# A change to a kernel

A Trainium2 kernel in raw Bass. Each change is traced through the code before it is run; then its result is given, and at the end why.

## The inputs

From the reference program:

~~~python
kernel_name = 'mk_sandwich_d1_jaxref_r8_9dc564'
~~~

The reference program's inputs, by name, type and shape:

~~~text
L0_attn_x: float32 [8, 256, 128]
L0_attn_W_qkv: float32 [128, 384]
L0_attn_b_qkv: float32 [384]
L0_attn_W_out: float32 [128, 128]
L0_attn_b_out: float32 [128]
L0_attn_rel_bias: float32 [257, 16]
L0_ffn_w1_w: float32 [512, 128]
L0_ffn_w1_s: float32 [512]
L0_ffn_w2_w: float32 [512, 128]
L0_ffn_w2_s: float32 [512]
L0_ffn_h1_w: float32 [512, 512]
L0_ffn_h1_s: float32 [512]
L0_ffn_h2_w: float32 [512, 512]
L0_ffn_h2_s: float32 [512]
L0_ffn_w3_w: float32 [128, 512]
L0_ffn_w3_s: float32 [128]
~~~

## The kernel

This version passes the check below. Parts that the changes do not touch are left out, as marked.

~~~python
import concourse.bass as bass
from concourse import mybir
from contextlib import ExitStack
F32 = mybir.dt.float32
F32R = mybir.dt.float32r
I32 = mybir.dt.int32
AX = mybir.AxisListType
ALU = mybir.AluOpType
ACT = mybir.ActivationFunctionType
B, S, D = 8, 256, 128
H, DK = 16, 8
HID = 512
P = 128
EPS = 1e-5
TOK = B * S
NT = TOK // P
TPB = S // P
MAX_REL = 128
REL = 2 * MAX_REL + 1
WIN = P + S
EXT = WIN + P - 1
CH = 512
NCH = TOK // CH
TPC = CH // P
NK = HID // P
PAIRS = H // 2
GROUPS = H // 4
HALF = H // 2
PARTS = 4
KROWS = PARTS * DK
VC = DK + 1
# ... lines 32 to 34 left out
WCOLS = W3 + NK * D
WPIECE = 512
def windows(ap, start, step, count, width):
    return bass.AP(tensor=ap.tensor, offset=ap.offset + start, ap=[list(ap.ap[0]), [step, count], [1, width]])
def reverse(ap):
    n = ap.shape[-1]
    return bass.AP(tensor=ap.tensor, offset=ap.offset + n - 1, ap=[list(ap.ap[0]), [-1, n]])
# ... lines 42 to 47 stand in the diff
    with ctx:
        def sb(name, shape, dt=F32):
            return ctx.enter_context(nc.sbuf_tensor(name, shape, dt))
        def sem(name):
            return ctx.enter_context(nc.semaphore(name))
        ident = sb("ident", [P, P])
        identr = sb("identr", [P, P], F32R)
        wq_sb = sb("wq_sb", [P, D])
        wk_sb = sb("wk_sb", [P, D])
        wv_sb = sb("wv_sb", [P, D])
        wo_sb = sb("wo_sb", [P, D])
        bq_sb = sb("bq_sb", [P, 2])
        bv_bc = sb("bv_bc", [P, D])
# ... lines 61 to 77 stand in the diff
        k_rows = room[:, rows_at + 2 * HALF * S:rows_at + 4 * HALF * S].rearrange(
            "p (a h n) -> p a h n", a=2, h=HALF)
        g_parts = room[:, 0:2 * NK * TOK].rearrange("p (a k n) -> p a k n", a=2, k=NK)
        a1_parts = room[:, 2 * NK * TOK:2 * NK * (TOK + CH)].rearrange("p (a k n) -> p a k n", a=2, k=NK)
        vx = sb("vx", [P, NT, H, VC])
        v_near = sb("v_near", [P, 2, TPB, H, VC])
        big = sb("big", [P, NK * TOK])
        bias_max = big[:, 0:H * WIN].rearrange("p (h c) -> p h c", h=H)
        pad = sb("pad", [P, PADS])
        mx = sb("mx", [P, TPB, H])
        mrow = sb("mrow", [HALF, 2, S], F32R)
        ring = sb("ring", [P, PRING * 4 * S])
        probs = ring[:, :].rearrange("p (a k j n) -> p a k j n", a=PRING, k=2, j=2)
# ... lines 91 to 97 stand in the diff
        y_and_z = sb("y_and_z", [P, 2 * TPB * D])
        y = y_and_z[:, 0:TPB * D].rearrange("p (t d) -> p t d", t=TPB)
        z = y_and_z[:, TPB * D:2 * TPB * D].rearrange("p (t d) -> p t d", t=TPB)
        w_hi = sb("w_hi", [P, WCOLS], F32R)
        w_lo = big[:, 0:WCOLS]
        w_low_max = sb("w_low_max", [P, WCOLS // WPIECE])
        w_low_top = sb("w_low_top", [P, 1])
        w_low_any = sb("w_low_any", [1, 1])
        hs = sb("hs", [P, 4, NK])
        w3s_sb = sb("w3s_sb", [P, 1])
# ... lines 108 to 113 stand in the diff
        misc = ctx.enter_context(nc.psum_tensor("misc", [P, 512], F32))
# ... lines 115 to 134 stand in the diff
        xn_set = sem("xn_set")
        xnT_ready = sem("xnT_ready")
        xT_set = sem("xT_set")
        q_ready = sem("q_ready")
        k_ready = sem("k_ready")
        v_ready = sem("v_ready")
        qk_f_set = sem("qk_f_set")
# ... lines 142 to 148 stand in the diff
        ms_read = sem("ms_read")
        mT_ready = sem("mT_ready")
        mrow_set = sem("mrow_set")
        st_ready = sem("st_ready")
        exp_done = sem("exp_done")
# ... lines 154 to 194 left out
        out_done = sem("out_done")
        block = ctx.enter_context(nc.Block())
        def layer_parts(c, i, k):
            if i == 0:
# ... lines 199 to 206 stand in the diff
        PIECES_AT = ((), (0, 1), (), (2,), (3, 4), (5,), (6, 7), (8, 9, 10))
        @block.sync
# ... lines 209 to 254 stand in the diff
                if ahead:
                    sp.wait_ge(st_ready, b * PAIRS + PAIRS // 2)
                    load_rows(b + 2, par, 0)
                if more:
                    load_mrow(b + 1, 1 - par, 0)
                if ahead:
                    sp.wait_ge(st_ready, b * PAIRS + PAIRS)
                    load_rows(b + 2, par, 1)
            with sp.Fori(0, (B - 2) // 2) as i:
                batch(i * 2, 0)
                batch(i * 2 + 1, 1)
# ... lines 266 to 272 stand in the diff
                sp.dma_start(w_lo[:, at:at + src.shape[-1]], src).then_inc(ffn_w_in[i], 16)
            with sp.Fori(0, NCH) as c:
                sp.wait_ge(out_set, c + 1)
                sp.dma_start(ov[:, bass.ds(c * TPC, TPC), :], xs[:, bass.ds(c * TPC, TPC), :]).then_inc(out_done, 16)
            sp.wait_ge(out_done, NCH * 16)
        @block.gpsimd
# ... lines 279 to 300 stand in the diff
                                      vx[:, bass.ds(b * TPB, TPB), :, :]).then_inc(v_near_set, 1)
            keep_near(0, 0)
            keep_near(1, 1)
            def batch(b, par):
                pool.wait_ge(pv_ready, b * GROUPS + GROUPS)
                keep_near(b + 2, par)
                inv_std(b * 2 + NCH + 1, TPB)
                inv_std(b * 2 + NCH + 2, TPB)
            with pool.Fori(0, (B - 2) // 2) as i:
                batch(i * 2, 0)
                batch(i * 2 + 1, 1)
            for b in (B - 2, B - 1):
                inv_std(b * 2 + NCH + 1, TPB)
                inv_std(b * 2 + NCH + 2, TPB)
            with pool.Fori(0, NCH) as c:
                for k in range(0, NK, 2):
                    pool.wait_ge(g_hi_set, c * NK + (k + 1))
                    tok = bass.ds(c * CH, CH)
                    nc.gpsimd.tensor_tensor(g_parts[:, 1, k, tok], act_f[:, 0, k, :],
                                            g_parts[:, 0, k, tok].bitcast(F32), ALU.subtract).then_inc(g_lo_pool, 1)
            with pool.Fori(0, NCH) as c:
                inv_std(c + NCH + 2 * B + 1, TPC)
# ... lines 323 to 381 stand in the diff
                    hold(ms_ready, b * (2 * PAIRS) + (2 * s + it + 1))
                    for k in range(2):
                        h = 2 * s + k
                        col = P - it * P
                        last = nc.vector.tensor_tensor_reduce(
                            out=ms[it][:, k, :], in0=ms[it][:, k, :], in1=reverse(bias_max[:, h, WIN - S - col:WIN - col]), scale=1.0,
                            scalar=-3.4e38, op0=ALU.add, op1=ALU.max, accum_out=mx[:, it, h:h + 1])
                    last.then_inc(ms_read, 1)
            base = 2 * NCH
            def weigh(b, it):
                dve.wait_ge(o_ready, b * TPB + it + 1)
                heads = misc[:, :].rearrange("p (h c) -> p h c", h=H)
                n = b * 6 + base + 1 + it
                nc.vector.reciprocal(rsum[:, :], heads[:, :, DK]).then_inc(dve_order, 1)
                dve.wait_ge(dve_order, n)
                nc.vector.tensor_tensor(
# ... lines 398 to 403 stand in the diff
                                        bo_bc[:, :].rearrange("p (o d) -> p o d", o=1).broadcast_to((P, TPB, D)),
                                        ALU.add).then_inc(y_read, 1)
                hold(y_read, b + 1)
                moments(lambda t: y[:, t, :], TPB, b * 6 + base + 2)
            def residual(b, tile):
                dve.wait_ge(rstd_set, b * 2 + NCH + 1)
                for t in range(TPB):
                    last = normalize(y[:, t, :], y[:, t, :], t)
                last.then_inc(y_norm, 1)
                dve.wait_ge(y_norm, b + 1)
                xb = xs[:, bass.ds(b * TPB, TPB), :] if not isinstance(b, int) else xs[:, TPB * b:TPB * b + TPB, :]
                nc.vector.tensor_tensor(xb, xb, y[:, :, :], ALU.add).then_inc(x1_set, 1)
                hold(x1_set, b + 1)
                moments(lambda t: xs[:, bass.ds(b * TPB + t, 1), :].rearrange("p o d -> p (o d)"), TPB,
                        b * 6 + base + 4)
            def second_norm(b):
# ... lines 420 to 422 left out
                for t in range(TPB):
                    last = normalize(z[:, t, :], xs[:, bass.ds(b * TPB + t, 1), :].rearrange("p o d -> p (o d)"), t)
                last.then_inc(z_set, 1)
            def z_low(b):
                dve.wait_ge(z_hi_set, b + 1)
                tok = bass.ds(b * S, S)
                nc.vector.tensor_tensor(z_parts[:, 1, tok], misc[:, 0:S], z_parts[:, 0, tok].bitcast(F32),
                                        ALU.subtract).then_inc(z_lo_set, 1)
            def weights_low(piece):
                cols = slice(piece * WPIECE, (piece + 1) * WPIECE)
                dve.wait_ge(w_hi_set, piece + 1)
                nc.vector.tensor_tensor(w_lo[:, cols], w_lo[:, cols], w_hi[:, cols].bitcast(F32),
                                        ALU.subtract).then_inc(w_lo_set, 1)
# ... lines 436 to 440 left out
            def batch(b, par, post=True, more=True):
# ... lines 442 to 459 left out
            with dve.Fori(0, (B - 2) // 2) as i:
# ... lines 461 to 466 left out
            weigh(B - 1, 1)
            attn_moments(B - 1)
            residual(B - 1, None)
            second_norm(B - 1)
# ... lines 471 to 477 stand in the diff
                    tok = bass.ds(c * CH, CH)
                    nc.vector.tensor_tensor(g_parts[:, 1, k, tok], act_f[:, 0, k, :],
                                            g_parts[:, 0, k, tok].bitcast(F32), ALU.subtract).then_inc(g_lo_dve, 1)
                for k in range(NK):
# ... lines 482 to 487 left out
                    nc.vector.scalar_tensor_tensor(
                        out=act_f[:, 0, k, :], in0=bank[2 * k + 1], scalar=hs[:, 1, k:k + 1],
                        in1=gate[:, k % 2, :], op0=ALU.mult, op1=ALU.mult).then_inc(gate_set, 1)
# ... lines 491 to 494 left out
            with dve.Fori(1, NCH) as c:
                gates(c)
            base3 = base + 6 * B
            def layer_low(c, i):
                for k in range(NK):
                    dve.wait_ge((a1_hi_set, a2_hi_set)[i], c * NK + (k + 1))
                    hi, lo = layer_parts(c, i, k)
                    nc.vector.tensor_tensor(lo, act_f[:, i, k, :], hi.bitcast(F32),
                                            ALU.subtract).then_inc((a1_lo_set, a2_lo_set)[i], 1)
            def last_norm(c):
                dve.wait_ge(y3_set, c + 1)
                moments(lambda t: xn[:, t, :], TPC, c * 2 + base3)
                dve.wait_ge(rstd_set, c + (NCH + 2 * B + 1))
                for t in range(TPC):
                    last = normalize(xn[:, t, :], xn[:, t, :], t)
                last.then_inc(y3_norm, 1)
                dve.wait_ge(y3_norm, c + 1)
                xc = xs[:, bass.ds(c * TPC, TPC), :]
                nc.vector.tensor_tensor(xc, xc, xn[:, :, :], ALU.add).then_inc(out_set, 1)
            layer_low(0, 0)
            layer_low(0, 1)
            with dve.Fori(1, NCH) as c:
                layer_low(c, 0)
                layer_low(c, 1)
                last_norm(c - 1)
# ... lines 520 to 541 stand in the diff
                    act.wait_ge(mrow_in[half], b * 16)
                nc.scalar.mul(mrow[:, half, :], misc[0:HALF, 0:S], -1.0).then_inc(mrow_set, 1)
            def probabilities(b, s, first=False):
                act.wait_ge(st_ready, b * PAIRS + (s + 1))
                if not (first and s < PRING):
                    act.wait_ge(pv_ready, b * GROUPS + ((s - PRING) // 2 + 1))
                nc.scalar.activation(probs[:, s % PRING, :, :, :].rearrange("p k j n -> p (k j n)"),
                                     st[s % 2][:, :, :].rearrange("p k n -> p (k n)"), ACT.Exp).then_inc(exp_done, 1)
            def keep_weighted(b, par, g):
                act.wait_ge(pv_ready, b * GROUPS + (g + 1))
                nc.scalar.copy(oT[:, par, g, :], pv[:, 0:S]).then_inc(oT_set, 1)
            def keep_onT(b):
                act.wait_ge(onT_ready, b + 1)
                nc.scalar.copy(onT[:, :], misc[:, 0:S]).then_inc(onT_set, 1)
            def keep_zT(b):
                act.wait_ge(zT_ready, b + 1)
                nc.scalar.copy(z_parts[:, 0, bass.ds(b * S, S)], misc[:, 0:S]).then_inc(z_hi_set, 1)
            def weights_high(piece):
                act.wait_ge(ffn_w_in[matrix_of(piece)], 16)
                cols = slice(piece * WPIECE, (piece + 1) * WPIECE)
                nc.scalar.copy(w_hi[:, cols], w_lo[:, cols]).then_inc(w_hi_set, 1)
            minus_max(0, 0)
            def batch(b, par, first=False, more=True):
                for s in range(PAIRS):
                    if s == 1:
                        minus_max(b, 1)
                    if s == 4 and not first:
                        keep_onT(b - 1)
                    if s == 6 and more:
# ... lines 571 to 577 left out
                    if s == 0 and not first:
                        keep_weighted(b - 1, 1 - par, GROUPS - 1)
                    if s >= 2 and s % 2 == 0:
                        keep_weighted(b, par, s // 2 - 1)
            batch(0, 0, first=True)
            with act.Fori(0, (B - 2) // 2) as i:
                batch(i * 2 + 1, 1)
                batch(i * 2 + 2, 0)
            batch(B - 1, 1, more=False)
# ... lines 587 to 593 stand in the diff
                    nc.scalar.copy(g_parts[:, 0, k, bass.ds(c * CH, CH)], act_f[:, 0, k, :]).then_inc(g_hi_set, 1)
                for k in range(NK):
                    act.wait_ge(up_ready, c * NK + (k + 1))
                    if not (first and k < 2):
                        act.wait_ge(gate_set, c * NK + (k - 1))
                    nc.scalar.activation(gate[:, k % 2, :], bank[2 * k], ACT.Silu,
                                         scale=hs[:, 0, k:k + 1]).then_inc(silu_done, 1)
# ... lines 601 to 604 left out
            with act.Fori(1, NCH) as c:
                gates(c)
            def layer(c, i, first=False):
                ready, done, hi_set, lo_set = ((a1_ready, a1_set, a1_hi_set, a1_lo_set),
                                               (a2_ready, a2_set, a2_hi_set, a2_lo_set))[i]
                for k in range(NK):
                    act.wait_ge(ready, c * NK + (k + 1))
                    if not first:
                        act.wait_ge(lo_set, c * NK + (k - NK + 1))
                    nc.scalar.activation(act_f[:, i, k, :], bank[HBANK[i][k]], ACT.Gelu,
                                         scale=hs[:, 2 + i, k:k + 1]).then_inc(done, 1)
                    act.wait_ge(done, c * NK + (k + 1))
                    nc.scalar.copy(layer_parts(c, i, k)[0], act_f[:, i, k, :]).then_inc(hi_set, 1)
            def keep_y3T(c):
                act.wait_ge(y3_ready, c + 1)
                nc.scalar.mul(y3T[:, :], bank[7], w3s_sb[:, 0:1]).then_inc(y3T_set, 1)
            def keep_y3(c, first=False):
# ... lines 622 to 624 left out
                nc.scalar.copy(xn[:, :, :].rearrange("p t d -> p (t d)"), bank[7]).then_inc(y3_set, 1)
# ... lines 626 to 633 left out
            with act.Fori(2, NCH) as c:
                layer(c, 0)
                keep_y3T(c - 1)
                layer(c, 1)
                keep_y3(c - 1)
            keep_y3T(NCH - 1)
            keep_y3(NCH - 1)
# ... lines 641 to 668 stand in the diff
            def max_scores(b, par, s, first=False):
                if s % (PAIRS // 2) == 0:
                    pe.wait_ge(rows_in[s // (PAIRS // 2)][par], b * (ROW_DMAS * 8) + ROW_DMAS * (16 - 8 * par))
                for it in range(TPB):
                    if not (first and s == 0):
                        pe.wait_ge(ms_read, b * (2 * PAIRS) + (2 * s + it - 1))
                    for k in range(2):
                        h = 2 * s + k
                        last = mm(ms[it][:, k, :], rows(q_rows, par, h, 0)[:, it * P:(it + 1) * P],
                                  rows(k_rows, par, h, 0), start=True, stop=True)
                    last.then_inc(ms_ready, 1)
            def maxima_T(b, half):
                pe.wait_ge(ms_read, b * (2 * PAIRS) + PAIRS * (half + 1))
                for it in range(TPB):
                    last = mm(misc[0:HALF, it * P:(it + 1) * P], mx[:, it, half * HALF:(half + 1) * HALF],
                              ident[:, :], start=True, stop=True)
                last.then_inc(mT_ready, 1)
            def scores(b, par, s, first=False):
                if s % (PAIRS // 2) == 0:
# ... lines 688 to 700 stand in the diff
                pe.wait_ge(exp_done, b * PAIRS + (2 * g + 2))
                if g == 0:
                    pe.wait_ge(v_near_set, b + 1)
                if not (first and g == 0):
                    pe.wait_ge(oT_set, b * GROUPS + g)
                for j, jt in enumerate((1, 0)):
                    for r in range(4):
                        h = 4 * g + r
                        last = mm(pv[32 * r:32 * r + VC, 0:S], v_near[:, par, jt, h, :],
                                  probs[:, (2 * g + r // 2) % PRING, r % 2, j, :], start=(j == 0), stop=(j == 1))
                last.then_inc(pv_ready, 1)
            def back(b, par, it):
                if it == 0:
                    pe.wait_ge(oT_set, b * GROUPS + GROUPS)
                else:
                    pe.wait_ge(on_set, b * TPB + it)
                for g in range(GROUPS):
                    last = nc.tensor.transpose(misc[:, g * P:(g + 1) * P], oT[:, par, g, it * P:(it + 1) * P],
                                               ident[:, :])
                last.then_inc(o_ready, 1)
            def heads_T(b):
                pe.wait_ge(on_set, b * TPB + TPB)
                for it in range(TPB):
                    last = nc.tensor.transpose(misc[:, it * P:(it + 1) * P], on[:, it, :], ident[:, :])
                last.then_inc(onT_ready, 1)
            def project(b):
                pe.wait_ge(onT_set, b + 1)
                for it in range(TPB):
                    last = mm(misc[:, it * P:(it + 1) * P], onT[:, it * P:(it + 1) * P], wo_sb[:, :],
                              start=True, stop=True)
                last.then_inc(y_ready, 1)
            def norm_T(b):
                pe.wait_ge(z_set, b + 1)
                for it in range(TPB):
                    last = nc.tensor.transpose(misc[:, it * P:(it + 1) * P], z[:, it, :], ident[:, :])
                last.then_inc(zT_ready, 1)
            pe.wait_ge(qk_f_set, 2 * NCH)
            pe.wait_ge(v_set, NCH)
            for s in range(PAIRS):
# ... lines 740 to 747 stand in the diff
                    if more:
                        max_scores(b + 1, 1 - par, s)
                    if s == 1:
                        if not more:
# ... lines 752 to 754 left out
                        else:
                            pe.wait_ge(oT_set, b * GROUPS)
# ... lines 757 to 763 left out
                    scores(b, par, s, first)
                    if s == 0 and not first:
                        weighted(b - 1, 1 - par, GROUPS - 1)
                    if s >= 2 and s % 2 == 0:
                        weighted(b, par, s // 2 - 1, first)
                    if s == 1 and not first:
                        pe.wait_ge(mrow_set, b * 2 + 2)
                        back(b - 1, 1 - par, 0)
                    if s == 2 and not first:
                        back(b - 1, 1 - par, 1)
# ... lines 774 to 784 left out
            with pe.Fori(0, (B - 2) // 2) as i:
# ... lines 786 to 788 left out
            weighted(B - 1, 1, GROUPS - 1)
# ... lines 790 to 798 left out
            mm(bank[0][0:1, 0:P], w_low_top[:, :], ident[:, :], start=True, stop=True).then_inc(w_low_row, 1)
            def product(o, weight, x, exact, first=True, last=True):
                hi, lo = x
                w = w_hi[:, weight]
                mm(o, w, hi, start=first, stop=False)
                done = mm(o, w, lo, start=False, stop=last and exact)
                if not exact:
                    mm(o, w_lo[:, weight], hi.bitcast(F32), start=False, stop=False)
                    done = mm(o, w_lo[:, weight], lo.bitcast(F32), start=False, stop=last)
                return done
            def columns(at, j, k, width):
                return slice(at + j * width + k * P, at + j * width + (k + 1) * P)
            def gates(c, exact, first=False):
                zc = [z_parts[:, a, bass.ds(c * CH, CH)] for a in range(2)]
                for k in range(NK):
                    if not first:
                        pe.wait_ge(gate_set, c * NK + (k - NK + 1))
                    product(bank[2 * k], columns(W1, 0, k, HID), zc, exact)
                    product(bank[2 * k + 1], columns(W2, 0, k, HID), zc, exact).then_inc(up_ready, 1)
            def layer1(c, exact, first=False):
                for k in range(NK):
# ... lines 820 to 824 left out
                    for j in range(NK):
                        last = product(bank[HBANK[0][k]], columns(W_H1, j, k, HID), layer_parts(c, 1, j), exact,
                                       first=(j == 0), last=(j == NK - 1))
                    last.then_inc(a1_ready, 1)
            def layer2(c, exact, first=False):
                for k in range(NK):
                    if not first and k < 3:
                        pe.wait_ge(a2_set, c * NK + (k - NK + 1))
                    for j in range(NK):
                        if k == 0:
                            pe.wait_ge(a1_lo_set, c * NK + (j + 1))
                        last = product(bank[HBANK[1][k]], columns(W_H2, j, k, HID), layer_parts(c, 0, j), exact,
                                       first=(j == 0), last=(j == NK - 1))
                    last.then_inc(a2_ready, 1)
            def layer3(c, exact, first=False):
                if not first:
                    pe.wait_ge(y3_set, c)
                for j in range(NK):
                    pe.wait_ge(a2_lo_set, c * NK + (j + 1))
                    last = product(bank[7], columns(W3, j, 0, D), layer_parts(c, 1, j), exact,
                                       first=(j == 0), last=(j == NK - 1))
                last.then_inc(y3_ready, 1)
            def tokens_back(c):
                pe.wait_ge(y3T_set, c + 1)
                for t in range(TPC):
                    last = nc.tensor.transpose(bank[7][:, t * P:(t + 1) * P], y3T[:, t * P:(t + 1) * P], ident[:, :])
                last.then_inc(y3_back, 1)
            def ffn(exact):
                gates(0, exact, first=True)
                with pe.Fori(1, NCH) as c:
# ... lines 855 to 865 left out
                with pe.Fori(2, NCH) as c:
# ... lines 867 to 874 left out
            pe.wait_ge(oT_set, B * GROUPS)
# ... lines 876 to 884 left out
def kernel(**inputs):
    import numpy as np
    import concourse.bacc as bacc
    from concourse.bass_utils import run_bass_kernel_spmd
    a = {k.removeprefix("L0_"): np.asarray(v) for k, v in inputs.items()}
    w = a["attn_W_qkv"]
    bqkv = a["attn_b_qkv"]
# ... lines 892 to 903 stand in the diff
        "h1": weights(a["ffn_h1_w"]), "h1s": tiles(a["ffn_h1_s"]),
        "h2": weights(a["ffn_h2_w"]), "h2s": tiles(a["ffn_h2_s"]),
        "w3": weights(a["ffn_w3_w"]), "w3s": col(a["ffn_w3_s"]),
        "ident_in": np.eye(P, dtype=np.float32),
# ... lines 908 to 910 left out
    args = [nc.dram_tensor(k, v.shape, mybir.dt.from_np(v.dtype), kind="ExternalInput").ap() for k, v in arrays.items()]
    out = nc.dram_tensor("out", (TOK, D), F32, kind="ExternalOutput").ap()
    build(nc, *args, out)
    r = run_bass_kernel_spmd(nc, [arrays], core_ids=[0])
    return r.results[0]["out"].reshape(B, S, D)
~~~

## The check

Each version is built for the chip and then run in the instruction-level simulator with its race detector on. The run must end, and the outputs must be finite and agree with the reference within bounds. A version can fail by a data race, a semaphore race, a deadlock, NaN or inf, wrong values, a read of memory that it has not written, or a refusal by the build. The simulator fills memory that was never written with NaN and refuses most reads of bytes that still belong to an earlier tile.

## Change 1, to the kernel above

~~~diff
--- before.py
+++ after.py
@@ -42,6 +42,8 @@
 def reverse_rows(ap):
     (row, m), (_, n) = ap.ap[1], ap.ap[2]
     return bass.AP(tensor=ap.tensor, offset=ap.offset + n - 1, ap=[list(ap.ap[0]), [row, m], [-1, n]])
+def twice(ap):
+    return bass.AP(tensor=ap.tensor, offset=ap.offset, ap=[list(ap.ap[0]), [0, 2], list(ap.ap[1])])
 def build(nc, x, wq, wk, wv, bq, bk, bv, wo, bo, ext, ext_max, w1, s1, w2, s2, h1, h1s, h2, h2s, w3, w3s,
           ident_in, out):
     ctx = ExitStack()
@@ -61,17 +63,16 @@
         bo_bc = sb("bo_bc", [P, D])
         xs = sb("xs", [P, NT, D])
         stats = sb("stats", [P, TPC, 6])
-        mv = sb("mv", [P, TPC, 2])
-        rstd = sb("rstd", [P, TPC])
+        mv = sb("mv", [P, NT, 2])
+        rstd = sb("rstd", [P, NT])
         mhalf = sb("mhalf", [P, TPC])
         xn = sb("xn", [P, TPC, D])
         xT = sb("xT", [P, CH])
         z_parts = sb("z_parts", [P, 2, TOK], F32R)
-        qk_hi = z_parts[:, 0, 0:2 * CH].rearrange("p (i n) -> p i n", i=2)
-        qk_lo = z_parts[:, 1, 0:2 * CH].rearrange("p (i n) -> p i n", i=2)
-        room = sb("room", [P, 2 * H * WIN + 4 * HALF * S], F32R)
-        bias_hi = room[:, 0:H * WIN].rearrange("p (h c) -> p h c", h=H)
-        bias_lo = room[:, H * WIN:2 * H * WIN].rearrange("p (h c) -> p h c", h=H)
+        qk_hi = z_parts[:, 0, :].rearrange("p (a i n) -> p a i n", a=2, i=2)
+        qk_lo = z_parts[:, 1, :].rearrange("p (a i n) -> p a i n", a=2, i=2)
+        room = sb("room", [P, 2 * NK * (TOK + CH)], F32R)
+        table = room[:, 0:2 * H * WIN].rearrange("p (a h c) -> p a h c", a=2, h=H)
         rows_at = 2 * H * WIN
         q_rows = room[:, rows_at:rows_at + 2 * HALF * S].rearrange(
             "p (a h n) -> p a h n", a=2, h=HALF)
@@ -91,7 +92,7 @@
         bias_raw = ring[:, 0:2 * 4 * WIN].rearrange("p (a h c) -> p a h c", a=2, h=4)
         oT = big[:, H * WIN:H * WIN + 2 * GROUPS * S].rearrange(
             "p (a g n) -> p a g n", a=2, g=GROUPS)
-        qk_f = big[:, H * WIN:H * WIN + 2 * CH].rearrange("p (a n) -> p a n", a=2)
+        qk_f = big[:, H * WIN:H * WIN + 4 * CH].rearrange("p (a i n) -> p a i n", a=2, i=2)
         rsum = sb("rsum", [P, H])
         on = sb("on", [P, TPB, D])
         onT = sb("onT", [P, S])
@@ -108,6 +109,7 @@
         act_f = ring[:, 0:2 * NK * CH].rearrange("p (a k n) -> p a k n", a=2, k=NK)
         gate = sb("gate", [P, 2, CH])
         y3T = y_and_z[:, 0:CH]
+        x_norm = (xn, y_and_z[:, :].rearrange("p (t d) -> p t d", t=TPC))
         st = [ctx.enter_context(nc.psum_tensor(f"st{i}", [P, 2, 2 * S], F32)) for i in range(2)]
         ms = [ctx.enter_context(nc.psum_tensor(f"ms{i}", [P, 2, S], F32)) for i in range(2)]
         pv = ctx.enter_context(nc.psum_tensor("pv", [P, 512], F32))
@@ -115,20 +117,24 @@
         bank = [st[0][:, 0, :], st[0][:, 1, :], st[1][:, 0, :], st[1][:, 1, :],
                 ms[0][:, :, :].rearrange("p a n -> p (a n)"), ms[1][:, :, :].rearrange("p a n -> p (a n)"),
                 pv[:, :], misc[:, :]]
+        TBANK, QBANK, KBANK = (0, 4), (1, 5), (2, 7)
         HBANK = ((0, 1, 2, 3), (4, 5, 6, 3))
         q_dram = nc.dram_tensor("q_parts", (2, P, TOK), F32, kind="Internal").ap()
-        k_dram = nc.dram_tensor("k_parts", (2, P, TOK), F32, kind="Internal").ap()
-        x_in = sem("x_in")
+        k_dram = nc.dram_tensor("k_parts", (3, P, TOK), F32, kind="Internal").ap()
+        x_in = [sem(f"x_in{c}") for c in range(NCH)]
         qkv_w_in = sem("qkv_w_in")
+        out_w_in = sem("out_w_in")
         max_bias_in = sem("max_bias_in")
         raw_in = [sem(f"raw_in{i}") for i in range(2)]
         scales_in = sem("scales_in")
         ffn_w_in = [sem(f"ffn_w_in{i}") for i in range(5)]
         const_set = sem("const_set")
         psum_zeroed = sem("psum_zeroed")
+        bq_scaled = sem("bq_scaled")
         identr_set = sem("identr_set")
-        bias_hi_set = sem("bias_hi_set")
-        bias_lo_set = sem("bias_lo_set")
+        ones_set = sem("ones_set")
+        table_hi_set = sem("table_hi_set")
+        table_lo_set = sem("table_lo_set")
         dve_order = sem("dve_order")
         var_set = sem("var_set")
         rstd_set = sem("rstd_set")
@@ -142,7 +148,7 @@
         qk_hi_set = sem("qk_hi_set")
         qk_lo_set = sem("qk_lo_set")
         v_set = sem("v_set")
-        parts_out = sem("parts_out")
+        parts_out = [sem(f"parts_out{i}") for i in range(2)]
         rows_in = [[sem(f"rows_in{i}{p}") for p in range(2)] for i in range(2)]
         mrow_in = [sem(f"mrow_in{i}") for i in range(2)]
         ms_ready = sem("ms_ready")
@@ -199,8 +205,13 @@
                 return a1_parts[:, 0, k, :], a1_parts[:, 1, k, :]
             tok = bass.ds(c * CH, CH)
             return g_parts[:, 0, k, tok], g_parts[:, 1, k, tok]
-        ROW_DMAS = 2 * PARTS
-        PARTS_OUT = 4 * 16
+        ROW_DMAS = PARTS
+        PARTS_OUT = 5 * 16
+        def load_table(eng, g):
+            eng.dma_start(bias_raw[:, g % 2, :, :],
+                          bass.AP(tensor=ext.tensor, offset=4 * g * EXT,
+                                  ap=[[1, P], [EXT, 4], [1, WIN]])).then_inc(raw_in[g % 2], 16)
+        scale = float(1.0 / DK ** 0.5)
         def matrix_of(piece):
             return sum(piece * WPIECE >= at for at in (W2, W_H1, W_H2, W3))
         WPIECES = WCOLS // WPIECE
@@ -209,46 +220,43 @@
         def _(sp):
             xv = x.rearrange("(t p) d -> p t d", p=P)
             for c in range(NCH):
-                sp.dma_start(xs[:, c * TPC:(c + 1) * TPC, :], xv[:, c * TPC:(c + 1) * TPC, :]).then_inc(x_in, 16)
-                if c == 0:
-                    for dst, src in ((ident, ident_in), (wq_sb, wq), (wk_sb, wk), (wv_sb, wv), (bq_sb[:, 0:1], bq),
-                                     (bq_sb[:, 1:2], bk), (bv_bc, bv.broadcast_to((P, D))),
-                                     (wo_sb, wo), (bo_bc, bo.broadcast_to((P, D))), (w3s_sb, w3s)):
-                        sp.dma_start(dst[:, :], src).then_inc(qkv_w_in, 16)
+                sp.dma_start(xs[:, c * TPC:(c + 1) * TPC, :], xv[:, c * TPC:(c + 1) * TPC, :]).then_inc(x_in[c], 16)
             sp.dma_start(bias_max[:, :, :], bass.AP(tensor=ext_max.tensor, offset=0,
                                                     ap=[[1, P], [EXT, H], [1, WIN]])).then_inc(max_bias_in, 16)
-            for g in range(4):
-                if g >= 2:
-                    sp.wait_ge(bias_hi_set, g - 1)
-                    sp.wait_ge(bias_lo_set, g - 1)
-                sp.dma_start(bias_raw[:, g % 2, :, :],
-                             bass.AP(tensor=ext.tensor, offset=4 * g * EXT,
-                                     ap=[[1, P], [EXT, 4], [1, WIN]])).then_inc(raw_in[g % 2], 16)
-                if g == 1:
-                    with sp.Fori(0, NCH) as c:
-                        tok = bass.ds(c * CH, CH)
-                        sp.wait_ge(qk_hi_set, c * 2 + 2)
-                        sp.dma_start(q_dram[0, :, tok], qk_hi[:, 0, :].bitcast(F32)).then_inc(parts_out, 16)
-                        sp.dma_start(k_dram[0, :, tok], qk_hi[:, 1, :].bitcast(F32)).then_inc(parts_out, 16)
-                        sp.wait_ge(qk_lo_set, c * 2 + 2)
-                        sp.dma_start(q_dram[1, :, tok], qk_lo[:, 0, :].bitcast(F32)).then_inc(parts_out, 16)
-                        sp.dma_start(k_dram[1, :, tok], qk_lo[:, 1, :].bitcast(F32)).then_inc(parts_out, 16)
-                    sp.wait_ge(parts_out, NCH * PARTS_OUT)
-                    sp.wait_ge(const_set, 4)
+            def store_parts(c):
+                par, tok = c % 2, slice(c * CH, (c + 1) * CH)
+                sp.wait_ge(qk_hi_set, c * 2 + 2)
+                sp.dma_start(q_dram[0, :, tok], qk_hi[:, par, 0, :].bitcast(F32)).then_inc(parts_out[par], 16)
+                for plane in (0, 2):
+                    sp.dma_start(k_dram[plane, :, tok], qk_hi[:, par, 1, :].bitcast(F32)).then_inc(parts_out[par], 16)
+                sp.wait_ge(qk_lo_set, c * 2 + 2)
+                sp.dma_start(q_dram[1, :, tok], qk_lo[:, par, 0, :].bitcast(F32)).then_inc(parts_out[par], 16)
+                sp.dma_start(k_dram[1, :, tok], qk_lo[:, par, 1, :].bitcast(F32)).then_inc(parts_out[par], 16)
             def load_rows(b, par, half):
-                for c in range(PARTS):
+                for c in range(0, PARTS, 2):
                     r = 2 * 32 * half + DK * c
-                    for rows, dram, part in ((q_rows, q_dram, c // 2), (k_rows, k_dram, c % 2)):
-                        src = dram[part, 64 * half:64 * (half + 1), bass.ds(b * S, S)]
-                        sp.dma_start(rows[r:r + DK, par, :, :].bitcast(F32),
-                                     src.rearrange("(t d) n -> d t n", d=DK)).then_inc(rows_in[half][par], 16)
+                    for rows, dram, part in ((q_rows, q_dram, 0), (k_rows, k_dram, c // 2)):
+                        src = bass.AP(tensor=dram.tensor, offset=(part * P + half * HALF) * TOK + b * S,
+                                      ap=[[H * TOK, 2 * DK], [TOK, HALF], [1, S]])
+                        sp.dma_start(rows[r:r + 2 * DK, par, :, :].bitcast(F32), src).then_inc(rows_in[half][par], 16)
+            store_parts(0)
+            sp.wait_ge(parts_out[0], PARTS_OUT)
+            for half in range(2):
+                load_rows(0, 0, half)
+            store_parts(1)
+            for half in range(2):
+                load_rows(1, 1, half)
+            for g in (2, 3):
+                sp.wait_ge(table_hi_set, g - 1)
+                sp.wait_ge(table_lo_set, g - 1)
+                load_table(sp, g)
+                store_parts(g)
+            for par in range(2):
+                sp.wait_ge(parts_out[par], NCH // 2 * PARTS_OUT)
             def load_mrow(b, par, half):
                 sp.wait_ge(mrow_set, b * 2 + 1 + half)
                 r = 64 * half + KROWS
                 sp.dma_start(q_rows[r:r + 1, par, :, :].bitcast(F32), mrow[:, half, :].bitcast(F32)).then_inc(mrow_in[half], 16)
-            for b in range(2):
-                for half in range(2):
-                    load_rows(b, b, half)
             load_mrow(0, 0, 0)
             def batch(b, par, more=True, ahead=True):
                 load_mrow(b, par, 1)
@@ -266,7 +274,8 @@
             batch(B - 2, 0, ahead=False)
             batch(B - 1, 1, more=False, ahead=False)
             ov = out.rearrange("(t p) d -> p t d", p=P)
-            for i, (dst, src) in enumerate(((hs[:, 0, :], s1), (hs[:, 1, :], s2), (hs[:, 2, :], h1s), (hs[:, 3, :], h2s))):
+            for i, (dst, src) in enumerate(((hs[:, 0, :], s1), (hs[:, 1, :], s2), (hs[:, 2, :], h1s), (hs[:, 3, :], h2s),
+                                              (w3s_sb[:, :], w3s))):
                 sp.dma_start(dst, src).then_inc(scales_in, 16)
             sp.wait_ge(ms_read, B * 2 * PAIRS)
             for i, (at, src) in enumerate(((W1, w1), (W2, w2), (W_H1, h1), (W_H2, h2), (W3, w3))):
@@ -279,22 +288,26 @@
         def _(pool):
             nc.gpsimd.memset(mhalf[:, :], -0.5).then_inc(const_set, 1)
             pool.wait_ge(const_set, 1)
-            nc.gpsimd.memset(vx[:, :, :, DK:VC], 1.0).then_inc(const_set, 1)
-            for n, r in ((2, KROWS), (3, 64 + KROWS)):
-                pool.wait_ge(const_set, n)
-                nc.gpsimd.memset(k_rows[r:r + 1, :, :, :].bitcast(F32), 1.0).then_inc(const_set, 1)
-            def inv_std(n, width):
+            def inv_std(n, width, at=0):
                 pool.wait_ge(var_set, n)
-                nc.gpsimd.tensor_tensor(rstd[:, 0:width], mv[:, 0:width, 1], mhalf[:, 0:width],
+                nc.gpsimd.tensor_tensor(rstd[:, at:at + width], mv[:, at:at + width, 1], mhalf[:, 0:width],
                                         ALU.pow).then_inc(rstd_set, 1)
-            pool.wait_ge(const_set, 4)
-            with pool.Fori(0, NCH) as c:
-                inv_std(c + 1, TPC)
-            for g in range(4):
-                pool.wait_ge(bias_hi_set, g + 1)
-                nc.gpsimd.tensor_tensor(bias_lo[:, 4 * g:4 * g + 4, :], reverse_rows(bias_raw[:, g % 2, :, :]),
-                                        bias_hi[:, 4 * g:4 * g + 4, :].bitcast(F32),
-                                        ALU.subtract).then_inc(bias_lo_set, 1)
+            for c in range(NCH):
+                inv_std(c + 1, TPC, c * TPC)
+                if c == 0:
+                    nc.gpsimd.memset(vx[:, :, :, DK:VC], 1.0).then_inc(const_set, 1)
+            for g in range(GROUPS):
+                pool.wait_ge(table_hi_set, g + 1)
+                nc.gpsimd.tensor_tensor(table[:, 1, 4 * g:4 * g + 4, :], reverse_rows(bias_raw[:, g % 2, :, :]),
+                                        table[:, 0, 4 * g:4 * g + 4, :].bitcast(F32),
+                                        ALU.subtract).then_inc(table_lo_set, 1)
+                if g == 1:
+                    pool.wait_ge(table_lo_set, 2)
+                    nc.gpsimd.memset(k_rows[KROWS:KROWS + 1, :, :, :].bitcast(F32), 1.0).then_inc(ones_set, 1)
+                    pool.wait_ge(ones_set, 1)
+                    r = 64 + KROWS
+                    nc.gpsimd.memset(k_rows[r:r + 1, :, :, :].bitcast(F32), 1.0).then_inc(ones_set, 1)
+                    pool.wait_ge(ones_set, 2)
             pool.wait_ge(v_set, NCH)
             def keep_near(b, par):
                 nc.gpsimd.tensor_copy(v_near[:, par, :, :, :],
@@ -323,59 +336,60 @@
         @block.vector
         def _(dve):
             nc.vector.memset(pv[:, :], 0.0).then_inc(psum_zeroed, 1)
-            dve.wait_ge(qkv_w_in, 160)
-            nc.vector.tensor_copy(identr[:, :], ident[:, :]).then_inc(identr_set, 1)
             held = [0]
             def hold(semaphore, value):
                 dve.wait_ge(semaphore, value)
                 if not isinstance(value, int):
                     held[0] += 1
                     nc.vector.memset(pad[0:1, held[0] % PADS:held[0] % PADS + 1], 0.0)
-            def moments(src, tiles, base):
+            def moments(src, tiles, base, at=0):
                 for t in range(tiles):
                     last = nc.vector.bn_stats(stats[:, t, :], src(t))
                 last.then_inc(dve_order, 1)
                 hold(dve_order, base + 1)
                 for t in range(tiles):
-                    last = nc.vector.bn_aggr(mv[:, t, :], stats[:, t, :])
+                    last = nc.vector.bn_aggr(mv[:, at + t, :], stats[:, t, :])
                 last.then_inc(dve_order, 1)
                 dve.wait_ge(dve_order, base + 2)
-                nc.vector.tensor_scalar(mv[:, 0:tiles, 1], mv[:, 0:tiles, 1], EPS, None, ALU.add).then_inc(var_set, 1)
-            def normalize(dst, src, t):
-                return nc.vector.tensor_scalar(dst, src, mv[:, t, 0:1], rstd[:, t:t + 1], ALU.subtract, ALU.mult)
-            scale = float(1.0 / DK ** 0.5)
-            dve.wait_ge(x_in, NCH * 16)
-            dve.wait_ge(const_set, 4)
-            def chunk(c, first=False):
-                tile = lambda t: xs[:, bass.ds(c * TPC + t, 1), :].rearrange("p o d -> p (o d)")
-                moments(tile, TPC, c * 2)
+                var = mv[:, at:at + tiles, 1]
+                nc.vector.tensor_scalar(var, var, EPS, None, ALU.add).then_inc(var_set, 1)
+            def normalize(dst, src, t, at=0):
+                return nc.vector.tensor_scalar(dst, src, mv[:, at + t, 0:1], rstd[:, at + t:at + t + 1],
+                                               ALU.subtract, ALU.mult)
+            def x_moments(c):
+                dve.wait_ge(x_in[c], 16)
+                moments(lambda t: xs[:, c * TPC + t, :], TPC, c * 2, c * TPC)
+            def x_normalize(c):
                 dve.wait_ge(rstd_set, c + 1)
-                if not first:
-                    dve.wait_ge(xnT_ready, c)
+                if c >= 2:
+                    dve.wait_ge(xnT_ready, c - 1)
                 for t in range(TPC):
-                    last = normalize(xn[:, t, :], tile(t), t)
+                    last = normalize(x_norm[c % 2][:, t, :], xs[:, c * TPC + t, :], t, c * TPC)
                 last.then_inc(xn_set, 1)
-                if not first:
-                    dve.wait_ge(qk_hi_set, c * 2)
-                for i, ready in ((0, q_ready), (1, k_ready)):
-                    dve.wait_ge(ready, c + 1)
-                    nc.vector.tensor_scalar(qk_f[:, i, :], bank[1 + i], bq_sb[:, i:i + 1], scale if i == 0 else 1.0,
-                                            ALU.add, ALU.mult).then_inc(qk_f_set, 1)
+            x_moments(0)
+            x_moments(1)
+            x_normalize(0)
+            dve.wait_ge(qkv_w_in, 112)
+            nc.vector.tensor_scalar(bq_sb[:, 0:1], bq_sb[:, 0:1], scale, None, ALU.mult).then_inc(bq_scaled, 1)
+            x_moments(2)
+            x_moments(3)
+            nc.vector.tensor_copy(identr[:, :], ident[:, :]).then_inc(identr_set, 1)
+            for c in range(NCH):
+                if c + 1 < NCH:
+                    x_normalize(c + 1)
                 dve.wait_ge(v_ready, c + 1)
+                dve.wait_ge(const_set, 2)
                 nc.vector.tensor_tensor(
-                    vx[:, bass.ds(c * TPC, TPC), :, 0:DK],
+                    vx[:, c * TPC:(c + 1) * TPC, :, 0:DK],
                     bank[3].rearrange("p (t h d) -> p t h d", t=TPC, h=H),
                     bv_bc[:, :].rearrange("p (o h d) -> p o h d", o=1, h=H).broadcast_to((P, TPC, H, DK)),
                     ALU.add).then_inc(v_set, 1)
-                if not first:
-                    dve.wait_ge(parts_out, c * PARTS_OUT)
+                if c >= 2:
+                    dve.wait_ge(parts_out[c % 2], PARTS_OUT)
                 for i in range(2):
                     dve.wait_ge(qk_hi_set, c * 2 + (i + 1))
-                    nc.vector.tensor_tensor(qk_lo[:, i, :], qk_f[:, i, :], qk_hi[:, i, :].bitcast(F32),
-                                            ALU.subtract).then_inc(qk_lo_set, 1)
-            chunk(0, first=True)
-            with dve.Fori(1, NCH) as c:
-                chunk(c)
+                    nc.vector.tensor_tensor(qk_lo[:, c % 2, i, :], qk_f[:, c % 2, i, :],
+                                            qk_hi[:, c % 2, i, :].bitcast(F32), ALU.subtract).then_inc(qk_lo_set, 1)
             dve.wait_ge(max_bias_in, 16)
             def maxima(b, s):
                 for it in range(TPB):
@@ -398,6 +412,7 @@
                     on[:, it, :].rearrange("p (h d) -> p h d", h=H), heads[:, :, 0:DK],
                     rsum[:, :].rearrange("p (h o) -> p h o", o=1).broadcast_to((P, H, DK)),
                     ALU.mult).then_inc(on_set, 1)
+            dve.wait_ge(out_w_in, 32)
             def attn_moments(b):
                 dve.wait_ge(y_ready, b + 1)
                 nc.vector.tensor_tensor(y[:, :, :], misc[:, 0:TPB * D].rearrange("p (t d) -> p t d", t=TPB),
@@ -471,7 +486,7 @@
             z_low(B - 1)
             dve.wait_ge(w_low_row, 1)
             nc.vector.tensor_reduce(w_low_any[:, :], bank[0][0:1, 0:P], AX.X, ALU.max).then_inc(w_low_any_set, 1)
-            dve.wait_ge(scales_in, 64)
+            dve.wait_ge(scales_in, 80)
             def gates(c, first=False):
                 def low(k):
                     dve.wait_ge(g_hi_set, c * NK + (k + 1))
@@ -520,22 +535,36 @@
             last_norm(NCH - 1)
         @block.scalar
         def _(act):
-            def chunk(c, first=False):
+            for dst, src in ((ident, ident_in), (wq_sb, wq), (wk_sb, wk), (wv_sb, wv), (bq_sb[:, 0:1], bq),
+                             (bq_sb[:, 1:2], bk), (bv_bc, bv.broadcast_to((P, D)))):
+                act.dma_start(dst[:, :], src).then_inc(qkv_w_in, 16)
+            for g in range(2):
+                load_table(act, g)
+            for dst, src in ((wo_sb, wo), (bo_bc, bo.broadcast_to((P, D)))):
+                act.dma_start(dst[:, :], src).then_inc(out_w_in, 16)
+            act.wait_ge(bq_scaled, 1)
+            def keep_xT(c):
                 act.wait_ge(xnT_ready, c + 1)
-                if not first:
+                if c > 0:
                     act.wait_ge(v_ready, c)
-                nc.scalar.copy(xT[:, :], bank[0]).then_inc(xT_set, 1)
-                if not first:
-                    act.wait_ge(parts_out, c * PARTS_OUT)
+                nc.scalar.copy(xT[:, :], bank[TBANK[c % 2]]).then_inc(xT_set, 1)
+            keep_xT(0)
+            for c in range(NCH):
+                if c >= 2:
+                    act.wait_ge(qk_lo_set, (c - 1) * 2)
+                for i, (ready, banks) in enumerate(((q_ready, QBANK), (k_ready, KBANK))):
+                    act.wait_ge(ready, c + 1)
+                    nc.scalar.activation(qk_f[:, c % 2, i, :], bank[banks[c % 2]], ACT.Identity,
+                                         bias=bq_sb[:, i:i + 1], scale=scale if i == 0 else 1.0).then_inc(qk_f_set, 1)
+                if c + 1 < NCH:
+                    keep_xT(c + 1)
+                if c >= 2:
+                    act.wait_ge(parts_out[c % 2], PARTS_OUT)
                 for i in range(2):
                     act.wait_ge(qk_f_set, c * 2 + (i + 1))
-                    nc.scalar.copy(qk_hi[:, i, :], qk_f[:, i, :]).then_inc(qk_hi_set, 1)
-            chunk(0, first=True)
-            with act.Fori(1, NCH) as c:
-                chunk(c)
-            for g in range(4):
-                act.wait_ge(raw_in[g % 2], 16 * (g // 2 + 1))
-                nc.scalar.copy(bias_hi[:, 4 * g:4 * g + 4, :], reverse_rows(bias_raw[:, g % 2, :, :])).then_inc(bias_hi_set, 1)
+                    nc.scalar.copy(qk_hi[:, c % 2, i, :], qk_f[:, c % 2, i, :]).then_inc(qk_hi_set, 1)
+                act.wait_ge(raw_in[c % 2], 16 * (c // 2 + 1))
+                nc.scalar.copy(table[:, 0, 4 * c:4 * c + 4, :], reverse_rows(bias_raw[:, c % 2, :, :])).then_inc(table_hi_set, 1)
             def minus_max(b, half):
                 act.wait_ge(mT_ready, b * 2 + 1 + half)
                 if not (isinstance(b, int) and b == 0):
@@ -587,7 +616,7 @@
             keep_weighted(B - 1, 1, GROUPS - 1)
             keep_onT(B - 1)
             keep_zT(B - 1)
-            act.wait_ge(scales_in, 64)
+            act.wait_ge(scales_in, 80)
             def gates(c, first=False):
                 def high(k):
                     act.wait_ge(gate_set, c * NK + (k + 1))
@@ -641,28 +670,30 @@
         @block.tensor
         def _(pe):
             mm = nc.tensor.matmul
-            pe.wait_ge(qkv_w_in, 160)
-            def chunk(c, first=False):
+            pe.wait_ge(qkv_w_in, 112)
+            def x_T(c):
                 pe.wait_ge(xn_set, c + 1)
-                if not first:
-                    pe.wait_ge(xT_set, c)
+                if c >= 2:
+                    pe.wait_ge(xT_set, c - 1)
                 for t in range(TPC):
-                    last = nc.tensor.transpose(bank[0][:, t * P:(t + 1) * P], xn[:, t, :], ident[:, :])
+                    last = nc.tensor.transpose(bank[TBANK[c % 2]][:, t * P:(t + 1) * P], x_norm[c % 2][:, t, :],
+                                               ident[:, :])
                 last.then_inc(xnT_ready, 1)
+            x_T(0)
+            for c in range(NCH):
+                if c + 1 < NCH:
+                    x_T(c + 1)
                 pe.wait_ge(xT_set, c + 1)
-                if not first:
-                    pe.wait_ge(qk_f_set, c * 2)
-                mm(bank[1], wq_sb[:, :], xT[:, :], start=True, stop=True).then_inc(q_ready, 1)
-                mm(bank[2], wk_sb[:, :], xT[:, :], start=True, stop=True).then_inc(k_ready, 1)
-                if not first:
+                if c >= 2:
+                    pe.wait_ge(qk_f_set, (c - 1) * 2)
+                mm(bank[QBANK[c % 2]], wq_sb[:, :], xT[:, :], start=True, stop=True).then_inc(q_ready, 1)
+                mm(bank[KBANK[c % 2]], wk_sb[:, :], xT[:, :], start=True, stop=True).then_inc(k_ready, 1)
+                if c > 0:
                     pe.wait_ge(v_set, c)
                 for t in range(TPC):
                     last = mm(bank[3][:, t * P:(t + 1) * P], xT[:, t * P:(t + 1) * P], wv_sb[:, :],
                               start=True, stop=True)
                 last.then_inc(v_ready, 1)
-            chunk(0, first=True)
-            with pe.Fori(1, NCH) as c:
-                chunk(c)
             def rows(r, par, h, extra):
                 r0 = 64 * (h // HALF)
                 return r[r0:r0 + KROWS + extra, par, h % HALF, :]
@@ -688,13 +719,16 @@
                     pe.wait_ge(mrow_in[s // (PAIRS // 2)], b * 16 + 16)
                 if not (first and s < 2):
                     pe.wait_ge(exp_done, b * PAIRS + (s - 1))
+                if first:
+                    pe.wait_ge(table_lo_set, s // 2 + 1)
+                for k in range(2):
+                    for a in range(2):
+                        mm(st[s % 2][:, k, :], identr[:, :], windows(table[:, a, 2 * s + k, :], 0, P, 2, S),
+                           start=(a == 0), stop=False)
                 for k in range(2):
                     h = 2 * s + k
-                    o = st[s % 2][:, k, :]
-                    mm(o, identr[:, :], windows(bias_hi[:, h, :], 0, P, 2, S), start=True, stop=False)
-                    mm(o, identr[:, :], windows(bias_lo[:, h, :], 0, P, 2, S), start=False, stop=False)
                     for j, jt in enumerate((1, 0)):
-                        last = mm(o[:, j * S:(j + 1) * S], rows(k_rows, par, h, 1)[:, jt * P:(jt + 1) * P],
+                        last = mm(st[s % 2][:, k, j * S:(j + 1) * S], rows(k_rows, par, h, 1)[:, jt * P:(jt + 1) * P],
                                   rows(q_rows, par, h, 1), start=False, stop=(j == 1))
                 last.then_inc(st_ready, 1)
             def weighted(b, par, g, first=False):
@@ -740,8 +774,8 @@
                 max_scores(0, 0, s, first=True)
             maxima_T(0, 0)
             pe.wait_ge(identr_set, 1)
-            pe.wait_ge(bias_hi_set, 4)
-            pe.wait_ge(bias_lo_set, 4)
+            pe.wait_ge(ones_set, 2)
+            pe.wait_ge(out_w_in, 32)
             pe.wait_ge(psum_zeroed, 1)
             def batch(b, par, first=False, more=True):
                 for s in range(PAIRS):
@@ -892,12 +926,13 @@
     rel = np.ascontiguousarray(a["attn_rel_bias"].T)
     pad = ((0, 0), (P - 1, EXT - REL - (P - 1)))
     col = lambda v: v.reshape(-1, 1)
+    by_dim = lambda m: m.reshape(-1, H, DK).transpose(0, 2, 1).reshape(-1, D)
     tiles = lambda v: v.reshape(NK, P).T
     weights = lambda m: m.T.reshape(NK, P, -1).transpose(1, 0, 2).reshape(P, -1)
     arrays = {
         "x": a["attn_x"].reshape(TOK, D),
-        "wq": w[:, 0:D], "wk": w[:, D:2 * D], "wv": w[:, 2 * D:3 * D],
-        "bq": col(bqkv[0:D]), "bk": col(bqkv[D:2 * D]), "bv": bqkv[None, 2 * D:3 * D],
+        "wq": by_dim(w[:, 0:D]), "wk": by_dim(w[:, D:2 * D]), "wv": w[:, 2 * D:3 * D],
+        "bq": by_dim(bqkv[None, 0:D]).T, "bk": by_dim(bqkv[None, D:2 * D]).T, "bv": bqkv[None, 2 * D:3 * D],
         "wo": a["attn_W_out"], "bo": a["attn_b_out"][None, :],
         "ext": np.pad(rel, pad, mode="edge")[:, ::-1], "ext_max": np.pad(rel[:, ::-1], pad, mode="edge")[:, ::-1],
         "w1": a["ffn_w1_w"].T, "s1": tiles(a["ffn_w1_s"]), "w2": a["ffn_w2_w"].T, "s2": tiles(a["ffn_w2_s"]),
~~~

### Trace

1. The diff, in order.
- `twice` is added; no printed line uses it.
- `mv`, `rstd` widen to NT. `qk_hi`, `qk_lo`, `qk_f` get two slots. `room` becomes `2*NK*(TOK+CH)`, and `table` merges hi and lo bias. `x_norm` pairs `xn` with `y_and_z`.
- TBANK, QBANK, KBANK are (0,4), (1,5), (2,7). `k_dram` gets 3 planes. `x_in` and `parts_out` are split; `out_w_in`, `bq_scaled`, `ones_set`, `table_hi_set`, `table_lo_set` are new.
- SP: `store_parts`, wider `load_rows`, table loads for g=2,3; `scales_in` totals 80.
- Pool: static `inv_std`, the vx ones, table lo, the k ones rows.
- DVE: unrolled moments and normalization, scaled bq, low parts.
- ACT: weight and table DMAs, `keep_xT`, biased activation, high parts, table hi.
- PE: pipelined chunks. `scores` takes a wait on `table_lo_set`, and the wait for all four bias groups goes.
- Host: `by_dim` reorders wq, wk, bq, bk.

2. Sizes. Old `room` is 2·16·384 + 4·8·256 = 20480 words; new is 2·4·2560 = 20480. `qk_f` ends at 6144+2048 = 8192, the size of `big`. `qk_hi` takes 2048 of TOK=2048. `x_norm[1]` is 512 words, equal to 2·TPB·D. mv and rstd grow by only a few dozen words. Space holds.

3. Do the wider row loads read the right planes? A source row is `(part*128 + half*8)` plus d·16 + h, with d in 0..15; d≥8 enters the next plane. For q: hi, lo, then hi, lo. For k: `c//2`=0 gives planes 0,1 (hi, lo), and 1 gives planes 1,2 (lo, hi). The products are hh, ll, hl, lh, all four. The last k row is 128+8+240+7 = 383 of 384. `by_dim` puts head h, dim d at column d·16+h, which agrees. Each load has 4 DMAs, 64 counts; the PE waits are 64 for b=0, 128 for b=2, and 32+32=64 for b=1, par=1. Values and counts agree.

4. Are batches 0 and 1 loaded too early? Both lie in tokens 0..511, chunk 0. SP waits `parts_out[0]` at 80 (five DMAs), and chunk 1 stores touch tokens 512..1023. Later loads follow waits for 160 on both semaphores. No overlap.

5. Could 80 on `parts_out[0]` be filled by chunk 2 stores? `store_parts(2)` needs `qk_hi_set` 6, and ACT writes those parts only after its own wait for 80. DVE's wait for 80 therefore rests on chunk 0's five stores. Chunk 3 uses `parts_out[1]` in the same way. Closed.

6. Weights and bias. Seven ACT DMAs give 112, awaited by DVE and PE. DVE scales bq, then increments `bq_scaled`, which ACT awaits. `scale*q + scale*bq` equals the old `(q+bq)*scale`. `out_w_in` 32 is awaited before `bo_bc` and `wo_sb` are used. Five scale DMAs give 80.

7. Chunk pipeline. At c=0 PE does x_T(1), which needs xn_set 2, and DVE issues x_normalize(1) first. At c=2 x_T(3) waits xT_set 2, freeing bank 4. For c=2 the Q and K banks wait qk_f_set 2, the release of chunk 0. `keep_xT(c+1)` waits v_ready c+1, so the PE has finished with xT. x_normalize(2) waits xnT_ready 1 before reusing xn. At c=3 ACT waits qk_lo_set 4, freeing slot 1. dve_order runs 1..8, meeting base 2·NCH. All of these close.

8. Can the table path deadlock? ACT at c=2 waits raw_in[0] 32. SP loads g=2 after store_parts(1) and table_hi/lo 1. Pool's inv_std calls need only var_set 4, which DVE reaches without the PE. ACT at c=3 waits raw_in[1] 32 after publishing hi 8; SP first needs hi 6 and lo 6, then table_hi/lo 2, and Pool makes lo 2 from hi 2. No cycle.

9. Pool rows. vx ones raise const_set to 2, awaited by DVE before v_set; Pool's keep_near follows v_set 4. The k ones are on partitions 32 and 96, outside the loaded 0..31 and 64..95, and PE awaits ones_set 2. Closed.

10. The removed `pe.wait_ge(bias_hi_set, 4)` and `pe.wait_ge(bias_lo_set, 4)` also ordered something else. `bias_raw` is `ring[:, 0:3072]`, and `probs` is the same `ring` in slots of 2·2·256 = 1024 words. Does anything now keep the exponentials off raw bias that Pool still reads?
- For s=0, PE waits `table_lo_set` 1, plus the earlier `ones_set` 2, which implies lo 2. It then signals st_ready 1.
- ACT's `probabilities(0, 0, first=True)` waits st_ready 1; the pv_ready wait is skipped for s<PRING. It writes ring[0:1024].
- Pool at g=2 reads `bias_raw[:, 0, :, :]`, ring[0:1536], and signals only lo 3. At g=3 it reads ring[1536:3072] and signals lo 4.
- s=1 writes ring[1024:2048] with the same table wait, crossing both reads. PRING is not printed, but slot 0 begins at word 0 whatever its value.

11. Is there another chain from Pool's lo 3 to exp(0)? ACT has issued hi 4 by then, but that says nothing of Pool's reads for g=2 and g=3. SP waits at most table_lo 2 before `load_mrow`. `maxima` follows ms_ready, `minus_max` follows mT_ready, and max_scores follows rows_in, qk_f_set 8 and v_set 4. v_near_set would cover Pool's reads, but `weighted` takes it for g=0 only after scores(2). The ACT batch body is partly left out, but those lines are unchanged and could not name the new `table_lo_set`. The Trainium skill's overview says engines run in parallel and synchronize only through semaphores, so Pool's read and ACT's write are unordered. Usual timing may put Pool first, but no wait requires it.

12. In `scores`, heads 2s and 2s+1 lie in group s//2, so the table data itself is ready. Each bank gets its start=True matmul before the later ones, so the reordered accumulation keeps its sums. Only the ring reuse stays open.

13. Weighing: counts, layout, banks and progress close. The fault found is Pool's table_lo subtraction for g=2 and g=3 reading `ring` against ACT's first exponentials writing it. A detector that follows ordering should report it in batch 0, before any output is compared. The forecast is a data race.

Verdict before the run: it fails with a data race (chance of passing: 17 in 100).

### Result

The version failed with a data race.

~~~text
RaceCondition: Single-core race (core 0)
WRITE(ring) without proper synchronization with prior op READ(ring) which is Pool instruction #16, but this WRITE is only synchronized with Pool instructions through #15.
Prior Instruction I-277 :  PL TensorTensor wait:S[table_hi_set]>=3 out=[dt.float32r@room_set+9216:[[20480, 128], [1, 1536]]] in=[dt.float32@ring_set+383:[[4096, 128], [384, 4], [-1, 384]], dt.float32@room_set+3072:[[20480, 128], [1, 1536]]] op=AluOpType.subtract  update:S[table_lo_set]++1
Current Instruction I-1425 : ACT Activation wait:S[st_ready]>=1 out=[dt.float32@ring_set:[[4096, 128], [1, 1024]]] in=[dt.float32@st0_set:[[1024, 128], [1, 1024]], 0, 1, 0] func=ActivationFunctionType.Exp  update:S[exp_done]++1
~~~

## Trying a fix

Step 10 found it: Pool #16, I-277, is the g=2 subtraction on `ring`; ACT I-1425 is exp for s=0. ACT needs `table_lo_set` 4, also covering g=3 against s=1 and s=2. Waiting there leaves PE's per-group scores as the change wanted.

~~~diff
--- before.py
+++ after.py
@@ -591,4 +591,5 @@
                 nc.scalar.copy(w_hi[:, cols], w_lo[:, cols]).then_inc(w_hi_set, 1)
             minus_max(0, 0)
+            act.wait_ge(table_lo_set, 4)
             def batch(b, par, first=False, more=True):
                 for s in range(PAIRS):
~~~

Count 4 needs all four Pool subtractions, so every read of `bias_raw` precedes the first exponential. No cycle arises: lo 4 rests on ACT's earlier hi copies, SP's table loads and part stores, none needing the first batch. The wait adds no space and no increment. The remaining risk is a second fault behind this one, in the rewritten row loads or left-out lines; the counts and aliases checked show none. Chance of passing: 86 in 100.

The patched version passed the check.

The pass confirms that waiting for all four subtractions closes the race; it was not run on a chip. The patch cures the fault. It holds `minus_max(0, 1)` too, and s=0 needs only count 3. "leaves PE's per-group scores" is too wide: from s=2 PE waits `exp_done`, now behind count 4, so only s=0 and s=1 can precede it. Count 3 before s=0 and 4 before s=1 would be finer.

## Why change 1 failed

By the message's rule, a write must be synchronized with the earlier read of the same storage. The removed `pe.wait_ge(bias_lo_set, 4)` had kept every matmul of `scores`, and through `st_ready` every exponential, behind Pool's last bias subtraction. The new per-group wait covers a group's `table` operands and the raw reads up to that group, not the raw reads of later groups.

On a chip the order is equally missing, because the skill's overview has engines synchronize only through semaphores. An early `Exp` would corrupt the low bias parts. Whether timing exposes it is not run.

The trace in hindsight. Steps 10 and 11 decided it: the removed waits, the alias in `ring`, and the search for another chain from `table_lo_set` 3.



The result bears out step 11 on the left-out ACT lines: the write was synchronized with Pool only up to the instruction before the g=2 subtraction. The g=3 read against the exponentials of s=1 and s=2 is the same fault by the code, though the message does not name it; the patched version's count of 4 covers it too. Step 8's freedom from deadlock is supported by the patched version in the simulator only.

The message also settles PRING: a `ring` row of 4096 words holds four slots of 1024.

To carry over. When one wait for all groups is split into a wait per group, check every buffer the old wait protected, including storage that the group's raw source shares with a later engine's output, as well as the operand the new wait names.
